# A change to a kernel

A Trainium2 kernel in Tile. Each change is traced through the code before it is run; then its result is given, and at the end why.

## The inputs

The reference program's inputs, by name, type and shape:

~~~text
L0_attn_hidden_states: float32 [8, 256, 256]
L0_attn_Wq: float32 [2048, 256]
L0_attn_Wk: float32 [2048, 256]
L0_attn_Wv: float32 [4096, 256]
L0_attn_Wo: float32 [256, 4096]
L0_attn_Wq_conv: float32 [2048, 128, 4]
L0_attn_bq_conv: float32 [2048]
L0_attn_Wk_conv: float32 [2048, 128, 4]
L0_attn_bk_conv: float32 [2048]
L0_attn_Wg: float32 [16, 256]
L0_attn_bg: float32 [16]
L0_attn_Wb: float32 [16, 256]
L0_attn_bb: float32 [16]
L0_ffn_gate_w: float32 [256, 7]
L0_ffn_expert_bias: float32 [7]
L0_ffn_shared_w1: float32 [1, 256, 256]
L0_ffn_shared_w2: float32 [1, 128, 256]
L0_ffn_routed_w1: float32 [7, 256, 256]
L0_ffn_routed_w2: float32 [7, 128, 256]
L1_attn_w_qkv: float32 [768, 256]
L1_attn_w_swiglu: float32 [2048, 256]
L1_attn_w_out: float32 [256, 1024]
L1_ffn_gate_w: float32 [8, 256]
L1_ffn_w1: float32 [8, 176, 256]
L1_ffn_w2: float32 [8, 176, 256]
L1_ffn_w3: float32 [8, 256, 176]
L1_ffn_sw1: float32 [352, 256]
L1_ffn_sw2: float32 [352, 256]
L1_ffn_sw3: float32 [256, 352]
L2_attn_wq: float32 [256, 256]
L2_attn_bq: float32 [256]
L2_attn_wk: float32 [256, 256]
L2_attn_bk: float32 [256]
L2_attn_wv: float32 [256, 256]
L2_attn_bv: float32 [256]
L2_attn_wo: float32 [256, 256]
L2_attn_bo: float32 [256]
L2_ffn_Wsh_up: float32 [2, 256, 128]
L2_ffn_Wsh_down: float32 [2, 128, 256]
L2_ffn_Wrt_up: float32 [16, 256, 128]
L2_ffn_Wrt_down: float32 [16, 128, 256]
L2_ffn_W_router: float32 [256, 16]
L3_attn_Wq: float32 [16, 256]
L3_attn_Wk: float32 [16, 256]
L3_attn_Wog: float32 [256, 256]
L3_attn_Wig: float32 [256, 256]
L3_attn_g_weight: float32 [256]
L3_ffn_W_router: float32 [8, 256]
L3_ffn_W_sgate: float32 [1, 256]
L3_ffn_Ws_gate_up: float32 [256, 1408]
L3_ffn_Ws_down: float32 [704, 256]
L3_ffn_We_gate_up: float32 [8, 256, 352]
L3_ffn_We_down: float32 [8, 176, 256]
~~~

## The kernel

This version passes the check below. Parts that the changes do not touch are left out, as marked.

~~~python
from contextlib import ExitStack
import numpy as np
import concourse.bass as bass
import concourse.tile as tile
from concourse import mybir
from concourse._compat import with_exitstack
F32 = mybir.dt.float32
I32 = mybir.dt.int32
AF = mybir.ActivationFunctionType
ALU = mybir.AluOpType
AX = mybir.AxisListType
PSUM = bass.MemoryType.PSUM
DRAM = bass.MemoryType.DRAM
P = 128
B, S, D = 8, 256, 256
T = B * S
NT = T // P
NB = T // 512
KD2 = D // P
CAP = T // 7
NEG = -1.0e30
def _constants():
    c = {}
    i = np.arange(P)
    eye = np.eye(P, dtype=np.float32)
    c["ident"] = eye
    c["triu"] = (i[:, None] <= i[None, :]).astype(np.float32)
    c["ones"] = np.ones((P, P), np.float32)
    c["maskneg"] = np.where(i[None, :] <= i[:, None], 0.0, NEG).astype(np.float32)
    c["blk"] = ((i[:, None] <= i[None, :]) & (i[:, None] // 32 == i[None, :] // 32)).astype(np.float32)
    z = np.zeros((P, P), np.float32)
    c["dinit"] = np.concatenate([eye, z, eye, eye, z, eye], 1)
    first = (np.arange(2 * S) % 32 == 0).astype(np.float32)
    c["first"] = np.broadcast_to(first, (P, 2 * S))
    c["later"] = np.broadcast_to(1.0 - first, (P, 2 * S))
    same = (i[:, None] // NT == i[None, :] // NT).astype(np.float32)
    c["same"] = same
    c["before"] = same * (i[:, None] < i[None, :])
    c["qmask"] = np.where((i[:, None] // 8) % 4 == np.arange(4)[None, :], 1.0 / np.sqrt(np.float32(8)), 0.0)
    for e in (7, 8, 16):
        c[f"prio{e}"] = np.broadcast_to(np.tile(e - np.arange(e), NT), (P, NT * e))
    at, n = {}, 0
    for k, v in c.items():
        at[k] = (n, n + v.shape[1])
        n += v.shape[1]
    return np.concatenate([np.asarray(v, np.float32) for v in c.values()], 1), at
_CONST, _AT = _constants()
def _kmaj(w):
    return np.ascontiguousarray(w.reshape(KD2, P, -1).transpose(1, 0, 2))
def _up(mats, rows):
    out = np.zeros((P, rows // P, len(mats), KD2, P), np.float32)
    for m, w in enumerate(mats):
        full = np.zeros((D, rows), np.float32)
        full[:, : w.shape[1]] = w
        out[:, :, m] = full.reshape(KD2, P, rows // P, P).transpose(1, 2, 0, 3)
    return out
def _down(w, rows):
    full = np.zeros((rows, D), np.float32)
    full[: w.shape[0]] = w
    return np.ascontiguousarray(full.reshape(rows // P, P, D).transpose(1, 0, 2))
def _cols(w, n):
    return np.ascontiguousarray(w.reshape(n, P).T)
def _layout(i):
    g = {k: np.asarray(v) for k, v in i.items()}
    a = {"x": g["L0_attn_hidden_states"].reshape(T, D), "const": _CONST}
    cat = np.concatenate
    up = cat([g["L0_ffn_routed_w1"], g["L0_ffn_shared_w1"]], 0)
    a["f0_up"] = _up(
        [up[:, :, 128:].transpose(1, 0, 2).reshape(D, 1024), up[:, :, :128].transpose(1, 0, 2).reshape(D, 1024)], 1024
    )
    a["f0_dn"] = _down(cat([g["L0_ffn_routed_w2"], g["L0_ffn_shared_w2"]], 0).reshape(1024, D), 1024)
    a["f0_r"] = _kmaj(g["L0_ffn_gate_w"])
    a["f0_b"] = g["L0_ffn_expert_bias"].reshape(1, 7)
    hk = 16
    for n in "qk":
        a[f"a0_{n}"] = np.ascontiguousarray(g[f"L0_attn_W{n}"].reshape(hk, P, KD2, P).transpose(0, 3, 2, 1))
        a[f"a0_c{n}"] = np.ascontiguousarray(g[f"L0_attn_W{n}_conv"].reshape(hk, P, P, 4).transpose(0, 2, 3, 1))
        a[f"a0_b{n}"] = _cols(g[f"L0_attn_b{n}_conv"], hk)
    a["a0_v"] = np.ascontiguousarray(g["L0_attn_Wv"].reshape(hk, 256, KD2, P).transpose(0, 3, 2, 1))
    a["a0_o"] = np.ascontiguousarray(g["L0_attn_Wo"].reshape(D, hk, 2, P).transpose(1, 3, 2, 0))
    a["a0_gb"] = _kmaj(cat([g["L0_attn_Wb"], g["L0_attn_Wg"]], 0).T)
    a["a0_bgb"] = cat([g["L0_attn_bb"], g["L0_attn_bg"]]).reshape(32, 1)
    def rows(w):
        return w.reshape(-1, w.shape[-1]).T
    a["f1_up"] = _up(
        [cat([rows(g["L1_ffn_w1"]), g["L1_ffn_sw1"].T], 1), cat([rows(g["L1_ffn_w2"]), g["L1_ffn_sw2"].T], 1)], 1792
    )
    a["f1_dn"] = _down(cat([g["L1_ffn_w3"].transpose(0, 2, 1).reshape(-1, D), g["L1_ffn_sw3"].T], 0), 1792)
    a["f1_r"] = _kmaj(g["L1_ffn_gate_w"].T)
    a["a1_qkv"] = _kmaj(g["L1_attn_w_qkv"].T)
    sw = g["L1_attn_w_swiglu"]
    a["a1_up"] = _up([sw[1024:].T, sw[:1024].T], 1024)
    a["a1_dn"] = _down(g["L1_attn_w_out"].T, 1024)
    a["f2_up"] = _up([cat([g["L2_ffn_Wrt_up"], g["L2_ffn_Wsh_up"]], 0).transpose(1, 0, 2).reshape(D, 2304)], 2304)
    a["f2_dn"] = _down(cat([g["L2_ffn_Wrt_down"], g["L2_ffn_Wsh_down"]], 0).reshape(2304, D), 2304)
    a["f2_r"] = _kmaj(g["L2_ffn_W_router"])
    for n in "qkvo":
        a[f"a2_{n}"] = _kmaj(g[f"L2_attn_w{n}"].T)
    for n in "qk":
        a[f"a2_b{n}"] = _cols(g[f"L2_attn_b{n}"], 2)
    for n in "vo":
        a[f"a2_b{n}"] = g[f"L2_attn_b{n}"].reshape(1, D)
    ge, gs = g["L3_ffn_We_gate_up"], g["L3_ffn_Ws_gate_up"]
    def both(lo_e, hi_e, lo_s, hi_s):
        return cat([ge[:, :, lo_e:hi_e].transpose(1, 0, 2).reshape(D, -1), gs[:, lo_s:hi_s]], 1)
    a["f3_up"] = _up([both(0, 176, 0, 704), both(176, 352, 704, 1408)], 2176)
    a["f3_dn"] = _down(cat([g["L3_ffn_We_down"].reshape(-1, D), g["L3_ffn_Ws_down"]], 0), 2176)
    a["f3_r"] = _kmaj(cat([g["L3_ffn_W_router"], g["L3_ffn_W_sgate"]], 0).T)
    for n in "qk":
        w = np.zeros((D, 32), np.float32)
        w[:, :16] = g[f"L3_attn_W{n}"].T
        a[f"a3_{n}"] = _kmaj(w)
    a["a3_og"] = _kmaj(g["L3_attn_Wog"].T)
    a["a3_ig"] = _kmaj(g["L3_attn_Wig"].T)
    a["a3_g"] = g["L3_attn_g_weight"].reshape(1, D)
    return {k: np.ascontiguousarray(v) for k, v in a.items()}
class Net:
    def __init__(self, ctx, tc, io):
        self.tc, self.nc, self.io = tc, tc.nc, io
        nc = self.nc
        self.const = ctx.enter_context(tc.tile_pool(name="const", bufs=1))
        self.flow = ctx.enter_context(tc.tile_pool(name="flow", bufs=1))
        self.small = ctx.enter_context(tc.tile_pool(name="small", bufs=2))
        self.dram = ctx.enter_context(tc.tile_pool(name="dram", bufs=2, space=DRAM))
        self.psum = None
        self.x = []
        for i in range(NT):
            t = self.flow.tile([P, D], F32, tag=f"x{i}", name=f"x{i}")
            nc.sync.dma_start(t, io["x"][i * P : (i + 1) * P, :])
            self.x.append(t)
        self.c = {}
        for k in ("ident", "prio7", "prio8", "prio16"):
            self.c[k] = self.constant(self.const, k)
    def constant(self, pool, name):
        lo, hi = _AT[name]
        t = pool.tile([P, hi - lo], F32, tag=f"c_{name}", name=f"c_{name}", bufs=1)
        self.nc.sync.dma_start(t, self.io["const"][:, lo:hi])
        return t
    def load(self, pool, name, parts=1):
        src = self.io[name]
        t = pool.tile(list(src.shape), F32, tag=name, name=name, bufs=1)
        n = src.shape[1]
        step = -(-n // parts)
        for lo in range(0, n, step):
            hi = min(n, lo + step)
            self.nc.sync.dma_start(t[:, lo:hi], src[:, lo:hi])
        return t
    def row(self, pool, name):
        src = self.io[name]
        t = pool.tile([P, src.shape[1]], F32, tag=name, name=name, bufs=1)
        self.nc.sync.dma_start(t, src[0, :].partition_broadcast(P))
        return t
    def bank(self, tag, bufs=2):
        return self.psum.tile([P, 512], F32, tag=tag, name=tag, bufs=bufs)
    def rstd(self, out, var, scale, eps):
        nc = self.nc
        nc.vector.tensor_scalar(out, var, scale, eps, ALU.mult, ALU.add)
        nc.scalar.activation(out, out, AF.Sqrt)
        nc.vector.reciprocal(out, out)
    def to_columns(self, tiles, j):
        nc = self.nc
        hT = self.flow.tile([P, KD2, 512], F32, tag=f"hT{j}", name=f"hT{j}")
        for k in range(KD2):
            ps = self.bank("t")
            for q in range(4):
                nc.tensor.transpose(ps[:, q * P : (q + 1) * P], tiles[q][:, k * P : (k + 1) * P], self.c["ident"])
            (nc.vector.tensor_copy if k == 0 else nc.scalar.copy)(hT[:, k, :], ps)
        return hT
    def normed(self, keep=None):
        nc = self.nc
        out = []
        for j in range(NB):
            mv = self.small.tile([P, 4, 2], F32, tag="mv", name="mv")
            for q in range(4):
                st = self.small.tile([P, 6], F32, tag="st", name="st")
                nc.vector.bn_stats(st, self.x[4 * j + q])
                nc.vector.bn_aggr(mv[:, q, :], st)
            rs = self.small.tile([P, 4], F32, tag="rs", name="rs")
            self.rstd(rs, mv[:, :, 1], 1.0, 1e-5)
            tiles = []
            for q in range(4):
                if keep is None:
                    h = self.small.tile([P, D], F32, tag="h", name="h", bufs=5)
                else:
                    h = keep.tile([P, D], F32, tag=f"h{4 * j + q}", name=f"h{4 * j + q}")
                nc.vector.tensor_scalar(h, self.x[4 * j + q], mv[:, q, 0:1], rs[:, q : q + 1], ALU.subtract, ALU.mult)
                tiles.append(h)
            if keep is None:
                out.append(self.to_columns(tiles, j))
            else:
                out.append(tiles)
        return out
    def logits(self, pool, hT, wr):
        nc = self.nc
        n = wr.shape[2]
        ps = self.bank("t")
        for i in range(NT):
            for k in range(KD2):
                nc.tensor.matmul(
                    ps[:, i * n : (i + 1) * n],
                    lhsT=hT[i // 4][:, k, (i % 4) * P : (i % 4 + 1) * P],
                    rhs=wr[:, k, :],
                    start=(k == 0),
                    stop=(k == KD2 - 1),
                )
        lg = pool.tile([P, NT, n], F32, tag="lg", name="lg")
        nc.vector.tensor_copy(lg, ps[:, : NT * n].rearrange("p (i e) -> p i e", e=n))
        return lg
    def softmax(self, pool, lg, e):
        nc = self.nc
        m = pool.tile([P, NT], F32, tag="r_m", name="r_m")
        nc.vector.tensor_reduce(m, lg, AX.X, ALU.max)
        p = pool.tile([P, NT, e], F32, tag="r_p", name="r_p")
        nc.vector.tensor_tensor(p, lg, m.unsqueeze(2).to_broadcast([P, NT, e]), ALU.subtract)
        nc.scalar.activation(p, p, AF.Exp)
        s = pool.tile([P, NT], F32, tag="r_s", name="r_s")
        nc.vector.tensor_reduce(s, p, AX.X, ALU.add)
        nc.vector.reciprocal(s, s)
        nc.vector.tensor_tensor(p, p, s.unsqueeze(2).to_broadcast([P, NT, e]), ALU.mult)
        return p
    def top2(self, pool, p, e, out):
        nc = self.nc
        prio = self.c[f"prio{e}"].rearrange("p (i e) -> p i e", e=e)
        full = [P, NT, e]
        sel = []
        cur = p
        for n in range(2):
            m = pool.tile([P, NT], F32, tag="r_m", name="r_m")
            nc.vector.tensor_reduce(m, cur, AX.X, ALU.max)
            eq = pool.tile(full, F32, tag=f"r_eq{n}", name=f"r_eq{n}")
            nc.vector.tensor_tensor(eq, cur, m.unsqueeze(2).to_broadcast(full), ALU.is_equal)
            nc.vector.tensor_tensor(eq, eq, prio, ALU.mult)
            nc.vector.tensor_reduce(m, eq, AX.X, ALU.max)
            nc.vector.tensor_tensor(eq, eq, m.unsqueeze(2).to_broadcast(full), ALU.is_equal)
            sel.append(eq)
            if n == 0:
                cur = pool.tile(full, F32, tag="r_cur", name="r_cur")
                nc.vector.scalar_tensor_tensor(cur, eq, -2.0, p, ALU.mult, ALU.add)
        nc.vector.tensor_tensor(sel[0], sel[0], sel[1], ALU.add)
        nc.vector.tensor_tensor(out.rearrange("p e i -> p i e"), sel[0], p, ALU.mult)
    def rows_of(self, pool, w, n):
        nc = self.nc
        out = []
        for lo in range(0, n * NT, P):
            r = min(P, n * NT - lo)
            ps = self.bank("t")
            nc.tensor.transpose(ps[:r, :P], w[:, lo : lo + r], self.c["ident"])
            t = pool.tile([P, P], F32, tag="r_rows", name="r_rows")
            nc.vector.tensor_copy(t[:r, :], ps[:r, :P])
            out.append((lo, r, t))
        return out
    def by_token(self, rows, n):
        d = self.dram.tile([n * NT, P], F32, tag="wt", name="wt")
        for lo, r, t in rows:
            self.nc.sync.dma_start(d[lo : lo + r, :], t[:r, :])
        return d.rearrange("(e i) t -> e (i t)", i=NT)
    def glu(self, pool, hT, up, dn, func, weights=None, scale=1.0):
        for j in range(NB):
            self.glu_block(pool, hT[j], j, up, dn, func, weights, scale)
    def glu_block(self, pool, hT, j, up, dn, func, weights, scale):
        nc = self.nc
        nch, nm = up.shape[1], up.shape[2]
        mids = []
        for c in range(nch):
            ps = []
            for m in range(nm):
                t = self.bank("up", 4)
                for k in range(KD2):
                    nc.tensor.matmul(t, lhsT=up[:, c, m, k, :], rhs=hT[:, k, :], start=(k == 0), stop=(k == KD2 - 1))
                ps.append(t)
            mid = pool.tile([P, 512], F32, tag="mid", name="mid", bufs=nch + 4)
            ws = weights(c) if weights else []
            if nm == 1:
                nc.scalar.activation(mid, ps[0], func)
            else:
                act = pool.tile([P, 512], F32, tag="act", name="act", bufs=3)
                nc.scalar.activation(act, ps[0], func)
                nc.vector.tensor_tensor(mid, act, ps[1], ALU.mult)
            if ws:
                wb = pool.tile([P, 512], F32, tag="wb", name="wb", bufs=4)
                for lo, hi, row in ws:
                    nc.sync.dma_start(wb[lo:hi, :], row[j * 512 : (j + 1) * 512].partition_broadcast(hi - lo))
                nc.gpsimd.tensor_tensor(mid, mid, wb, ALU.mult)
            mids.append(mid)
        for q in range(4):
            i = 4 * j + q
            y = self.bank("y")
            for c in range(nch):
                nc.tensor.matmul(
                    y[:, :D], lhsT=mids[c][:, q * P : (q + 1) * P], rhs=dn[:, c, :], start=(c == 0), stop=(c == nch - 1)
                )
            nc.vector.scalar_tensor_tensor(self.x[i], y[:, :D], scale, self.x[i], ALU.mult, ALU.add)
def _moe_rows(d, e, width, shared=None):
    def of(c):
        out, lo = [], 0
        while lo < P:
            n = (c * P + lo) // width
            if n >= e:
                if shared is not None:
                    out.append((lo, P, shared))
                break
            hi = min(P, (n + 1) * width - c * P)
            out.append((lo, hi, d[n, :]))
            lo = hi
        return out
    return of
def ffn0(net, w):
    nc, tc = net.nc, net.tc
    with tc.tile_pool(name="f0", bufs=2, reuse_waits="tile") as pool:
        hT = net.normed()
        E, R = 7, 7 * NT
        lg = net.logits(pool, hT, w["f0_r"])
        nc.vector.tensor_tensor(lg, lg, w["f0_b"].unsqueeze(1).to_broadcast([P, NT, E]), ALU.add)
        aff = pool.tile([P, NT, E], F32, tag="aff", name="aff")
        nc.scalar.activation(aff, lg, AF.Sigmoid)
        score = pool.tile([P, E, NT], F32, tag="score", name="score")
        net.top2(pool, aff, E, score)
        sc = net.rows_of(pool, score.rearrange("p e i -> p (e i)"), E)[0][2][:R, :]
        thr = pool.tile([R, 1], F32, tag="thr", name="thr", bufs=1)
        cand = pool.tile([R, 1], F32, tag="cand", name="cand", bufs=1)
        junk = pool.tile([R, P], F32, tag="junk", name="junk", bufs=1)
        nc.vector.memset(thr, 0.0)
        def total(cnt, m):
            ps = net.bank("t")
            nc.tensor.matmul(ps[:R, 0:1], lhsT=w[m][:R, :R], rhs=cnt, start=True, stop=True)
            return ps[:R, 0:1]
        for bit in range(29, -1, -1):
            nc.vector.tensor_scalar(cand.bitcast(I32), thr.bitcast(I32), 1 << bit, None, ALU.bitwise_or)
            cnt = pool.tile([R, 1], F32, tag="cnt", name="cnt")
            nc.vector.tensor_scalar(junk, sc, cand[:, 0:1], None, ALU.is_ge, ALU.add, accum_out=cnt)
            hit = pool.tile([R, 1], F32, tag="hit", name="hit")
            nc.vector.scalar_tensor_tensor(hit, total(cnt, "same"), CAP - 0.5, cand, ALU.is_ge, ALU.mult)
            nc.vector.tensor_tensor(thr, thr, hit, ALU.max)
        above = pool.tile([R, P], F32, tag="above", name="above", bufs=1)
        equal = pool.tile([R, P], F32, tag="equal", name="equal", bufs=1)
        n_above = pool.tile([R, 1], F32, tag="n_above", name="n_above", bufs=1)
        n_equal = pool.tile([R, 1], F32, tag="n_equal", name="n_equal", bufs=1)
        nc.vector.tensor_scalar(above, sc, thr[:, 0:1], None, ALU.is_gt, ALU.add, accum_out=n_above)
        nc.vector.tensor_scalar(equal, sc, thr[:, 0:1], None, ALU.is_equal, ALU.add, accum_out=n_equal)
        room = pool.tile([R, 1], F32, tag="room", name="room", bufs=1)
        nc.vector.tensor_scalar(room, total(n_above, "same"), -1.0, float(CAP), ALU.mult, ALU.add)
        before = pool.tile([R, 1], F32, tag="before_n", name="before_n", bufs=1)
        nc.vector.tensor_copy(before, total(n_equal, "before"))
        rank = pool.tile([R, P], F32, tag="rank", name="rank", bufs=1)
# ... lines 345 to 348 left out
        wt = pool.tile([R, P], F32, tag="wt_sb", name="wt_sb", bufs=1)
# ... lines 350 to 352 left out
def attn0(net):
    nc, tc = net.nc, net.tc
    HK = 16
    with tc.tile_pool(name="a0", bufs=2, reuse_waits="tile") as pool:
        hT = net.normed()
# ... lines 358 to 361 left out
        gb = pool.tile([32, T], F32, tag="gb", name="gb", bufs=1)
# ... lines 363 to 367 left out
        gd = net.dram.tile([32, T], F32, tag="gd", name="gd")
        nc.sync.dma_start(gd, gb)
        dec = pool.tile([HK, B, 384], F32, tag="dec", name="dec", bufs=1)
# ... lines 371 to 375 left out
        dd = net.dram.tile([HK, B * 384], F32, tag="dd", name="dd")
        nc.sync.dma_start(dd, dec.rearrange("p b t -> p (b t)"))
        pads = []
        for n in range(4):
            t = pool.tile([P, 2, 259], F32, tag=f"pad{n}", name=f"pad{n}", bufs=1)
            nc.gpsimd.memset(t, 0.0)
            pads.append(t)
        for h in range(HK):
            ws = {}
            for n in ("q", "k", "cq", "ck", "v", "o"):
                src = net.io[f"a0_{n}"]
                t = pool.tile(list(src.shape[1:]), F32, tag=f"w{n}", name=f"w{n}")
                nc.sync.dma_start(t, src[h])
                ws[n] = t
            for j in range(NB):
                dbc = pool.tile([P, 768], F32, tag="dbc", name="dbc")
                nc.sync.dma_start(dbc, dd[h, j * 768 : (j + 1) * 768].partition_broadcast(P))
                gbc = pool.tile([P, 512], F32, tag="gbc", name="gbc")
                nc.sync.dma_start(gbc, gd[HK + h, j * 512 : (j + 1) * 512].partition_broadcast(P))
                decay = pool.tile([P, 768], F32, tag="decay", name="decay")
                nc.vector.tensor_tensor_scan(decay, dbc, dinit, 0.0, ALU.mult, ALU.add)
                cols = {}
                for n in "qk":
# ... lines 399 to 414 left out
                    t = pool.tile([P, 512], F32, tag=f"{n}T", name=f"{n}T")
                    nc.scalar.activation(t, pc, AF.Silu, bias=bias[n][:, h : h + 1])
                    cols[n] = t
                v = pool.tile([P, 4, 256], F32, tag="v", name="v")
# ... lines 419 to 431 left out
                for b in range(2):
# ... lines 433 to 441 left out
                    att = pool.tile([P, 384], F32, tag="att", name="att", bufs=3)
# ... lines 443 to 452 left out
                    oT = pool.tile([P, 2, 256], F32, tag="oT", name="oT", bufs=3)
# ... lines 454 to 456 left out
                    for u in range(2):
                        i = 4 * j + 2 * b + u
                        y = net.bank("y")
                        for vb in range(2):
# ... lines 461 to 466 left out
                            )
                        nc.vector.tensor_tensor(net.x[i], y[:, :D], net.x[i], ALU.add)
def ffn1(net, w):
    with net.tc.tile_pool(name="f1", bufs=2, reuse_waits="tile") as pool:
        hT = net.normed()
        E = 8
        lg = net.logits(pool, hT, w["f1_r"])
        p = net.softmax(pool, lg, E)
        comb = pool.tile([P, E, NT], F32, tag="comb", name="comb")
        net.top2(pool, p, E, comb)
        d = net.by_token(net.rows_of(pool, comb.rearrange("p e i -> p (e i)"), E), E)
        net.glu(pool, hT, w["f1_up"], w["f1_dn"], AF.Silu, _moe_rows(d, E, 176), 0.5)
def attn1(net):
    nc, tc = net.nc, net.tc
    EPS = 1.1920929e-07
    with tc.tile_pool(name="a1", bufs=2, reuse_waits="tile") as pool:
        wqkv = net.load(pool, "a1_qkv", parts=2)
        up = net.load(pool, "a1_up", parts=4)
        dn = net.load(pool, "a1_dn", parts=2)
        triu = net.constant(pool, "triu")
        ones = net.constant(pool, "ones")
        with tc.tile_pool(name="a1k", bufs=1, reuse_waits="tile") as keep:
            rows = net.normed(keep)
            qkv, rr = [], []
            for j in range(NB):
                ss = pool.tile([P, 4], F32, tag="ss", name="ss")
                scaled = []
                for q in range(4):
                    h, x = rows[j][q], net.x[4 * j + q]
                    nc.gpsimd.tensor_tensor(x, x, h, ALU.add)
                    junk = pool.tile([P, D], F32, tag="junk", name="junk")
                    nc.scalar.activation(junk, h, AF.Square, accum_out=ss[:, q : q + 1])
                net.rstd(ss, ss, 1.0 / D, EPS)
                for q in range(4):
                    h = pool.tile([P, D], F32, tag="hr", name="hr", bufs=5)
# ... lines 502 to 504 left out
                r = keep.tile([P, 8], F32, tag=f"r{j}", name=f"r{j}")
                for q in range(4):
                    t = keep.tile([P, 768], F32, tag=f"qkv{4 * j + q}", name=f"qkv{4 * j + q}")
# ... lines 508 to 518 left out
                    for n in range(2):
                        junk = pool.tile([P, D], F32, tag="junk", name="junk")
# ... lines 521 to 528 left out
            for j in range(NB):
                outs = []
                last = None
                for q in range(4):
                    i = 4 * j + q
                    t, r = qkv[i], rr[j]
                    w = pool.tile([P, 2, D], F32, tag="w", name="w", bufs=3)
                    nc.scalar.activation(w[:, 1, :], t[:, D : 2 * D], AF.Exp, scale=r[:, 4 + q : 5 + q])
                    eq = pool.tile([P, D], F32, tag="eq", name="eq")
# ... lines 538 to 548 left out
                    y = pool.tile([P, D], F32, tag="yv", name="yv", bufs=5)
                    nc.vector.tensor_tensor(y, cum[:, :D], eq, ALU.mult)
                    outs.append(y)
                yT.append(net.to_columns(outs, j))
        with tc.tile_pool(name="a1g", bufs=2, reuse_waits="tile") as mids:
            net.glu(mids, yT, up, dn, AF.Silu)
def ffn2(net, w):
    with net.tc.tile_pool(name="f2", bufs=2, reuse_waits="tile") as pool:
        hT = net.normed()
        E = 16
        lg = net.logits(pool, hT, w["f2_r"])
        p = net.softmax(pool, lg, E)
        comb = pool.tile([P, E, NT], F32, tag="comb", name="comb")
        net.top2(pool, p, E, comb)
        d = net.by_token(net.rows_of(pool, comb.rearrange("p e i -> p (e i)"), E), E)
        net.glu(pool, hT, w["f2_up"], w["f2_dn"], AF.Gelu, _moe_rows(d, E, P), 0.5)
def attn2(net):
    nc, tc = net.nc, net.tc
    NH, HD = 32, 8
    with tc.tile_pool(name="a2", bufs=2, reuse_waits="tile") as pool:
        hT = net.normed()
        wt = {n: net.load(pool, f"a2_{n}") for n in "qkvo"}
# ... lines 571 to 574 left out
        for j in range(NB):
            qx = pool.tile([P, 2, 4, 512], F32, tag="qx", name="qx")
            kT = pool.tile([P, 2, 512], F32, tag="kT", name="kT")
# ... lines 578 to 594 left out
            v = pool.tile([P, 4, D], F32, tag="v", name="v")
# ... lines 596 to 606 left out
            def scores(b, u, c, r, sums):
# ... lines 608 to 610 left out
                ps = net.psum.tile([P, 4, 256], F32, tag="sc", name="sc", bufs=2)
# ... lines 612 to 621 left out
                mx = pool.tile([P, 4], F32, tag="mx", name="mx", bufs=3)
                nc.vector.tensor_reduce(mx, ps[:, :, :ns], AX.X, ALU.max, negate=True)
                pt = pool.tile([P, 4, 256], F32, tag="pt", name="pt", bufs=3)
# ... lines 625 to 633 left out
            def values(b, u, c, r, pt, po):
                h0 = 16 * c + 4 * r
                pT = []
                for sb in range(u + 1):
                    tp = net.bank("t")
                    for n in range(4):
                        nc.tensor.transpose(
                            tp[:, n * P : (n + 1) * P], pt[:, n, sb * P : (sb + 1) * P], net.c["ident"]
                        )
                    t = pool.tile([P, 512], F32, tag="pT", name="pT", bufs=4)
                    nc.vector.tensor_copy(t, tp)
                    pT.append(t)
                for n in range(4):
                    hs = slice((h0 + n) * HD, (h0 + n + 1) * HD)
                    for sb in range(u + 1):
                        nc.tensor.matmul(
                            po[:, hs],
                            lhsT=pT[sb][:, n * P : (n + 1) * P],
                            rhs=v[:, 2 * b + sb, hs],
                            start=(sb == 0),
                            stop=(sb == u),
                        )
            def finish(b, u, sums, po):
                i = 4 * j + 2 * b + u
                nc.vector.reciprocal(sums, sums)
                o = pool.tile([P, NH, HD], F32, tag="o", name="o")
                nc.vector.tensor_tensor(
                    o,
                    po[:, :D].rearrange("p (h d) -> p h d", d=HD),
                    sums.unsqueeze(2).to_broadcast([P, NH, HD]),
                    ALU.mult,
                )
                of = o.rearrange("p h d -> p (h d)")
                tp = net.bank("t")
                for k in range(KD2):
                    nc.tensor.transpose(tp[:, k * P : (k + 1) * P], of[:, k * P : (k + 1) * P], net.c["ident"])
                oT = pool.tile([P, 256], F32, tag="oT", name="oT")
                nc.scalar.copy(oT, tp[:, :256])
                y = net.bank("y")
                for k in range(KD2):
                    nc.tensor.matmul(
                        y[:, :D], lhsT=oT[:, k * P : (k + 1) * P], rhs=wt["o"][:, k, :], start=(k == 0), stop=(k == 1)
                    )
                nc.gpsimd.tensor_tensor(net.x[i], net.x[i], bo, ALU.add)
                nc.vector.tensor_tensor(net.x[i], y[:, :D], net.x[i], ALU.add)
            before = None
            for b in range(2):
                for u in range(2):
                    sums = pool.tile([P, NH], F32, tag="sums", name="sums")
                    po = net.bank("y")
                    for c in range(2):
                        for r in range(4):
                            pt = scores(b, u, c, r, sums)
                            if before:
                                values(*before[0])
                                if before[1]:
                                    finish(*before[1])
                            before = (b, u, c, r, pt, po), (b, u, sums, po) if c == 1 and r == 3 else None
            values(*before[0])
            finish(*before[1])
def ffn3(net, w):
    nc = net.nc
    with net.tc.tile_pool(name="f3", bufs=2, reuse_waits="tile") as pool:
        hT = net.normed()
        E = 8
        lg = net.logits(pool, hT, w["f3_r"])
        comb = pool.tile([P, E + 1, NT], F32, tag="comb", name="comb")
        nc.scalar.activation(comb[:, E, :], lg[:, :, E], AF.Sigmoid)
        p = net.softmax(pool, lg[:, :, :E], E)
        net.top2(pool, p, E, comb[:, :E, :])
        d = net.by_token(net.rows_of(pool, comb.rearrange("p e i -> p (e i)"), E + 1), E + 1)
        net.glu(pool, hT, w["f3_up"], w["f3_dn"], AF.Silu, _moe_rows(d, E, 176, d[E, :]), 0.5)
def attn3(net):
    nc, tc = net.nc, net.tc
    CH = 32
    NC = S // CH
    with (
        tc.tile_pool(name="a3", bufs=2, reuse_waits="tile") as pool,
        tc.tile_pool(name="a3k", bufs=1, reuse_waits="tile") as keep,
    ):
# ... lines 714 to 717 left out
        first, later = net.constant(keep, "first"), net.constant(keep, "later")
        rows = net.normed(keep)
        hT = [net.to_columns(rows[j], j) for j in range(NB)]
        full = [P, 2, S]
        q = keep.tile(full, F32, tag="q", name="q")
        k = keep.tile(full, F32, tag="k", name="k")
# ... lines 724 to 737 left out
        flat = "p g t -> p (g t)"
        a = keep.tile(full, F32, tag="a", name="a")
        nc.scalar.activation(a, k, AF.Sigmoid, scale=-1.0)
        a1 = keep.tile(full, F32, tag="a1", name="a1")
        nc.gpsimd.tensor_tensor(a1.rearrange(flat), a.rearrange(flat), first, ALU.mult)
        nc.vector.tensor_tensor(a.rearrange(flat), a.rearrange(flat), later, ALU.mult)
        pr = keep.tile(full, F32, tag="pr", name="pr")
# ... lines 745 to 760 left out
        for g in range(2):
            for u in range(2):
                ps = net.bank("t")
                nc.tensor.transpose(ps[:, :P], ku[:, g, u * P : (u + 1) * P], net.c["ident"])
                t = keep.tile([P, P], F32, tag=f"kuT{g}{u}", name=f"kuT{g}{u}")
                nc.vector.tensor_copy(t, ps[:, :P])
                kuT[g, u] = t
        def tile_of(b, u):
            return rows[b // 2][2 * (b % 2) + u]
        state = {}
        zero = keep.tile([P, D], F32, tag="zero", name="zero")
        nc.gpsimd.memset(zero, 0.0)
        for g in range(2):
            state[g, 0] = zero
            for c in range(NC - 1):
# ... lines 776 to 782 left out
                s = keep.tile([P, D], F32, tag=f"s{g}{c}", name=f"s{g}{c}")
# ... lines 784 to 789 left out
        o = keep.tile([P, NT, D], F32, tag="o", name="o")
        ss = keep.tile([P, NT], F32, tag="ss", name="ss")
        for b in range(B):
# ... lines 793 to 798 left out
            att = pool.tile([P, 2, P], F32, tag="att", name="att")
# ... lines 800 to 802 left out
            for u in range(2):
# ... lines 804 to 815 left out
                junk = pool.tile([P, D], F32, tag="junk", name="junk")
                nc.scalar.activation(junk, o[:, i, :], AF.Square, accum_out=ss[:, i : i + 1])
        net.rstd(ss, ss, 1.0 / D, 1e-5)
        for i in range(NT):
            tp = net.bank("t")
            for kk in range(KD2):
                nc.tensor.transpose(tp[:, kk * P : (kk + 1) * P], o[:, i, kk * P : (kk + 1) * P], net.c["ident"])
            oT = pool.tile([P, 256], F32, tag="oT", name="oT")
# ... lines 824 to 835 left out
            sg = pool.tile([P, D], F32, tag="sg", name="sg")
            nc.scalar.activation(sg, go[:, :D], AF.Silu)
            rm = pool.tile([P, D], F32, tag="rm", name="rm")
# ... lines 839 to 841 left out
FFNS, ATTNS = (ffn0, ffn1, ffn2, ffn3), (attn0, attn1, attn2, attn3)
@with_exitstack
def kernel_body(ctx: ExitStack, tc: tile.TileContext, io, out: bass.AP):
    nc = tc.nc
    net = Net(ctx, tc, io)
    for layer in range(4):
        with tc.tile_pool(name=f"l{layer}", bufs=1, reuse_waits="tile") as pool:
            n = f"f{layer}"
            w = {f"{n}_r": net.load(pool, f"{n}_r")}
            if layer == 0:
                w["f0_b"] = net.row(pool, "f0_b")
                w["same"] = net.constant(pool, "same")
                w["before"] = net.constant(pool, "before")
            w[f"{n}_up"] = net.load(pool, f"{n}_up", parts=4)
            w[f"{n}_dn"] = net.load(pool, f"{n}_dn", parts=2)
            for step in range(3):
                with tc.tile_pool(name="psum", bufs=2, space=PSUM, reuse_waits="tile") as net.psum:
                    if step == 1:
                        ATTNS[layer](net)
                    else:
                        FFNS[layer](net, w)
    for i in range(NT):
        nc.sync.dma_start(out[i * P : (i + 1) * P, :], net.x[i])
def kernel(**inputs):
# ... lines 866 to 870 left out
    for name, a in _layout(inputs).items():
        arrays[f"in_{name}_dram"] = a
        io[name] = nc.dram_tensor(f"in_{name}_dram", a.shape, mybir.dt.from_np(a.dtype), kind="ExternalInput").ap()
    out = nc.dram_tensor("out_0_dram", (T, D), F32, kind="ExternalOutput").ap()
# ... lines 875 to 879 left out
~~~

## The check

Each version is built for the chip and then run in the instruction-level simulator with its race detector on. The run must end, and the outputs must be finite and agree with the reference within bounds. A version can fail by a data race, a semaphore race, a deadlock, NaN or inf, wrong values, a read of memory that it has not written, or a refusal by the build. The simulator fills memory that was never written with NaN and refuses most reads of bytes that still belong to an earlier tile. Tile gives a tile its slot at its first write; tiles of one tag take their slots in the order in which the code first writes them, while other ready work may be reordered; a deadlock over slots is found when the kernel is built.

## Change 1, to the kernel above

~~~diff
--- before.py
+++ after.py
@@ -19,6 +19,7 @@
 KD2 = D // P
 CAP = T // 7
 NEG = -1.0e30
+TILES = {e: (2 * T + e * (P - 1)) // P for e in (8, 16)}
 def _constants():
     c = {}
     i = np.arange(P)
@@ -37,6 +38,11 @@
     c["same"] = same
     c["before"] = same * (i[:, None] < i[None, :])
     c["qmask"] = np.where((i[:, None] // 8) % 4 == np.arange(4)[None, :], 1.0 / np.sqrt(np.float32(8)), 0.0)
+    c["below"] = (i[:, None] < i[None, :]).astype(np.float32)
+    c["steps"] = np.broadcast_to(128.0 * np.arange(16), (P, 16))
+    for e in (8, 16):
+        c[f"keep{e}"] = np.broadcast_to(np.tile(np.arange(NT) > 0, e), (P, e * NT))
+        c[f"slot{e}"] = np.broadcast_to(np.repeat(np.arange(TILES[e]), e), (P, TILES[e] * e))
     for e in (7, 8, 16):
         c[f"prio{e}"] = np.broadcast_to(np.tile(e - np.arange(e), NT), (P, NT * e))
     at, n = {}, 0
@@ -58,6 +64,11 @@
     full = np.zeros((rows, D), np.float32)
     full[: w.shape[0]] = w
     return np.ascontiguousarray(full.reshape(rows // P, P, D).transpose(1, 0, 2))
+def _experts(mats):
+    w = np.concatenate(mats, 2)
+    return np.ascontiguousarray(w.reshape(w.shape[0], KD2, P, -1).transpose(2, 0, 1, 3))
+def _experts_down(w, n):
+    return np.ascontiguousarray(w.reshape(w.shape[0], n, -1, D).transpose(2, 0, 1, 3))
 def _cols(w, n):
     return np.ascontiguousarray(w.reshape(n, P).T)
 def _layout(i):
@@ -80,19 +91,19 @@
     a["a0_o"] = np.ascontiguousarray(g["L0_attn_Wo"].reshape(D, hk, 2, P).transpose(1, 3, 2, 0))
     a["a0_gb"] = _kmaj(cat([g["L0_attn_Wb"], g["L0_attn_Wg"]], 0).T)
     a["a0_bgb"] = cat([g["L0_attn_bb"], g["L0_attn_bg"]]).reshape(32, 1)
-    def rows(w):
-        return w.reshape(-1, w.shape[-1]).T
-    a["f1_up"] = _up(
-        [cat([rows(g["L1_ffn_w1"]), g["L1_ffn_sw1"].T], 1), cat([rows(g["L1_ffn_w2"]), g["L1_ffn_sw2"].T], 1)], 1792
-    )
-    a["f1_dn"] = _down(cat([g["L1_ffn_w3"].transpose(0, 2, 1).reshape(-1, D), g["L1_ffn_sw3"].T], 0), 1792)
+    a["f1_eup"] = _experts([g["L1_ffn_w1"].transpose(0, 2, 1), g["L1_ffn_w2"].transpose(0, 2, 1)])
+    a["f1_edn"] = _experts_down(g["L1_ffn_w3"].transpose(0, 2, 1), 2)
+    a["f1_up"] = _up([g["L1_ffn_sw1"].T, g["L1_ffn_sw2"].T], 384)
+    a["f1_dn"] = _down(g["L1_ffn_sw3"].T, 384)
     a["f1_r"] = _kmaj(g["L1_ffn_gate_w"].T)
     a["a1_qkv"] = _kmaj(g["L1_attn_w_qkv"].T)
     sw = g["L1_attn_w_swiglu"]
     a["a1_up"] = _up([sw[1024:].T, sw[:1024].T], 1024)
     a["a1_dn"] = _down(g["L1_attn_w_out"].T, 1024)
-    a["f2_up"] = _up([cat([g["L2_ffn_Wrt_up"], g["L2_ffn_Wsh_up"]], 0).transpose(1, 0, 2).reshape(D, 2304)], 2304)
-    a["f2_dn"] = _down(cat([g["L2_ffn_Wrt_down"], g["L2_ffn_Wsh_down"]], 0).reshape(2304, D), 2304)
+    a["f2_eup"] = _experts([g["L2_ffn_Wrt_up"]])
+    a["f2_edn"] = _experts_down(g["L2_ffn_Wrt_down"], 1)
+    a["f2_up"] = _up([g["L2_ffn_Wsh_up"].transpose(1, 0, 2).reshape(D, 256)], 256)
+    a["f2_dn"] = _down(g["L2_ffn_Wsh_down"].reshape(256, D), 256)
     a["f2_r"] = _kmaj(g["L2_ffn_W_router"])
     for n in "qkvo":
         a[f"a2_{n}"] = _kmaj(g[f"L2_attn_w{n}"].T)
@@ -101,10 +112,10 @@
     for n in "vo":
         a[f"a2_b{n}"] = g[f"L2_attn_b{n}"].reshape(1, D)
     ge, gs = g["L3_ffn_We_gate_up"], g["L3_ffn_Ws_gate_up"]
-    def both(lo_e, hi_e, lo_s, hi_s):
-        return cat([ge[:, :, lo_e:hi_e].transpose(1, 0, 2).reshape(D, -1), gs[:, lo_s:hi_s]], 1)
-    a["f3_up"] = _up([both(0, 176, 0, 704), both(176, 352, 704, 1408)], 2176)
-    a["f3_dn"] = _down(cat([g["L3_ffn_We_down"].reshape(-1, D), g["L3_ffn_Ws_down"]], 0), 2176)
+    a["f3_eup"] = _experts([ge])
+    a["f3_edn"] = _experts_down(g["L3_ffn_We_down"], 2)
+    a["f3_up"] = _up([gs[:, :704], gs[:, 704:]], 768)
+    a["f3_dn"] = _down(g["L3_ffn_Ws_down"], 768)
     a["f3_r"] = _kmaj(cat([g["L3_ffn_W_router"], g["L3_ffn_W_sgate"]], 0).T)
     for n in "qk":
         w = np.zeros((D, 32), np.float32)
@@ -123,6 +134,13 @@
         self.small = ctx.enter_context(tc.tile_pool(name="small", bufs=2))
         self.dram = ctx.enter_context(tc.tile_pool(name="dram", bufs=2, space=DRAM))
         self.psum = None
+        self.uid = 0
+        self.sent = self.dram.tile([max(TILES.values()) * P, D], F32, tag="sent", name="sent", bufs=1)
+        self.back = self.dram.tile([max(TILES.values()) * P, D], F32, tag="back", name="back", bufs=1)
+        zero = self.const.tile([P, D], F32, tag="zero", name="zero")
+        nc.vector.memset(zero, 0.0)
+        for s in range(max(TILES.values())):
+            nc.gpsimd.dma_start(self.sent[s * P : (s + 1) * P, :], zero)
         self.x = []
         for i in range(NT):
             t = self.flow.tile([P, D], F32, tag=f"x{i}", name=f"x{i}")
@@ -254,10 +272,185 @@
         for lo, r, t in rows:
             self.nc.sync.dma_start(d[lo : lo + r, :], t[:r, :])
         return d.rearrange("(e i) t -> e (i t)", i=NT)
+    def route(self, pool, lg, e, const):
+        nc = self.nc
+        full = [P, NT, e]
+        n = TILES[e]
+        p = self.softmax(pool, lg, e)
+        prio = self.c[f"prio{e}"].rearrange("p (i e) -> p i e", e=e)
+        wt = pool.tile([P, 2, NT], F32, tag="r_wt", name="r_wt", bufs=1)
+        sel = pool.tile([P, 2, NT, e], F32, tag="r_sel", name="r_sel", bufs=1)
+        m = pool.tile([P, NT], F32, tag="r_m", name="r_m")
+        cur = p
+        for k in range(2):
+            eq = sel[:, k]
+            nc.vector.tensor_reduce(wt[:, k, :], cur, AX.X, ALU.max)
+            nc.vector.tensor_tensor(eq, cur, wt[:, k, :].unsqueeze(2).to_broadcast(full), ALU.is_equal)
+            nc.vector.tensor_tensor(eq, eq, prio, ALU.mult)
+            nc.vector.tensor_reduce(m, eq, AX.X, ALU.max)
+            nc.vector.tensor_tensor(eq, eq, m.unsqueeze(2).to_broadcast(full), ALU.is_equal)
+            if k == 0:
+                cur = pool.tile(full, F32, tag="r_cur", name="r_cur", bufs=1)
+                nc.vector.scalar_tensor_tensor(cur, eq, -2.0, p, ALU.mult, ALU.add)
+        both = pool.tile(full, F32, tag="r_both", name="r_both", bufs=1)
+        nc.vector.tensor_tensor(both, sel[:, 0], sel[:, 1], ALU.add)
+        flat = both.rearrange("p i e -> p (i e)")
+        total, before = self.bank("t"), self.bank("t")
+        nc.tensor.matmul(total[:, : NT * e], lhsT=const["ones"], rhs=flat, start=True, stop=True)
+        nc.tensor.matmul(before[:, : NT * e], lhsT=const["below"], rhs=flat, start=True, stop=True)
+        by_e = total[:, : NT * e].rearrange("p (i e) -> p e i", e=e)
+        cnt = pool.tile([P, e], F32, tag="r_cnt", name="r_cnt", bufs=1)
+        nc.vector.tensor_reduce(cnt, by_e, AX.X, ALU.add)
+        over = pool.tile([P, e, 16], F32, tag="r_over", name="r_over", bufs=1)
+        nc.vector.tensor_tensor(
+            over, cnt.unsqueeze(2).to_broadcast([P, e, 16]), const["steps"].unsqueeze(1).to_broadcast([P, e, 16]), ALU.is_gt
+        )
+        tiles = pool.tile([P, e], F32, tag="r_tiles", name="r_tiles", bufs=1)
+        nc.vector.tensor_reduce(tiles, over, AX.X, ALU.add)
+        end = pool.tile([P, e], F32, tag="r_end", name="r_end", bufs=1)
+        nc.vector.tensor_tensor_scan(end, const["ones"][:, :e], tiles, 0.0, ALU.mult, ALU.add)
+        add = pool.tile([P, e, NT], F32, tag="r_add", name="r_add", bufs=1)
+        nc.vector.tensor_copy(add[:, :, 1:], by_e[:, :, : NT - 1])
+        nc.vector.tensor_tensor(add[:, :, 0], end, tiles, ALU.subtract)
+        nc.vector.tensor_scalar(add[:, :, 0], add[:, :, 0], float(P), None, ALU.mult)
+        at = pool.tile([P, e, NT], F32, tag="r_at", name="r_at", bufs=1)
+        nc.vector.tensor_tensor_scan(
+            at.rearrange("p e i -> p (e i)"), const[f"keep{e}"], add.rearrange("p e i -> p (e i)"), 0.0, ALU.mult, ALU.add
+        )
+        pos = pool.tile(full, F32, tag="r_pos", name="r_pos", bufs=1)
+        nc.vector.tensor_tensor(
+            pos, at.rearrange("p e i -> p i e"), before[:, : NT * e].rearrange("p (i e) -> p i e", e=e), ALU.add
+        )
+        nc.vector.tensor_tensor(sel, sel, pos.unsqueeze(1).to_broadcast([P, 2, NT, e]), ALU.mult)
+        slot_f = pool.tile([P, 2, NT], F32, tag="r_slot_f", name="r_slot_f", bufs=1)
+        nc.vector.tensor_reduce(slot_f, sel, AX.X, ALU.add)
+        slot = pool.tile([P, 2, NT], I32, tag="r_slot", name="r_slot", bufs=1)
+        nc.vector.tensor_copy(slot, slot_f)
+        past = pool.tile([1, n, e], F32, tag="r_past", name="r_past", bufs=1)
+        nc.vector.tensor_tensor(
+            past,
+            end[0:1].unsqueeze(1).to_broadcast([1, n, e]),
+            const[f"slot{e}"][0:1].rearrange("p (s e) -> p s e", e=e),
+            ALU.is_le,
+        )
+        which_f = pool.tile([1, n], F32, tag="r_which_f", name="r_which_f", bufs=1)
+        nc.vector.tensor_reduce(which_f, past, AX.X, ALU.add)
+        nc.vector.tensor_scalar(which_f, which_f, float(e - 1), None, ALU.min)
+        which = pool.tile([1, n], I32, tag="r_which", name="r_which", bufs=1)
+        nc.vector.tensor_copy(which, which_f)
+        nc.vector.tensor_scalar(wt, wt, 0.5, None, ALU.mult)
+        return slot, wt, which
+    def experts(self, pool, rows, hT, lg, e, w, n, width, func, const, shared):
+        nc, tc = self.nc, self.tc
+        slot, wt, which = self.route(pool, lg, e, const)
+        up, dn = w[f"{n}_eup"], w[f"{n}_edn"]
+        two = up.shape[3] == 2 * width
+        parts, r = dn.shape[2], dn.shape[0]
+        nt = TILES[e]
+        sent, back = self.sent[: nt * P, :], self.back[: nt * P, :]
+        group = f"{n}{self.uid}"
+        self.uid += 1
+        for i in range(NT):
+            for k in range(2):
+                ins = nc.gpsimd.indirect_dma_start(
+                    out=sent,
+                    out_offset=bass.IndirectOffsetOnAxis(ap=slot[:, k, i : i + 1], axis=0),
+                    in_=rows[i],
+                    in_offset=None,
+                )
+                tc.declare_no_dep(ins.ins, group=group, reason="distinct slots")
+                tc.add_to_no_dep_group(group, ins.ins)
+        for j in range(NB):
+            shared(j)
+        G = 4
+        got, hs, mids, acts, whiches = {}, {}, {}, {}, {}
+        def fetch(s):
+            if s % G == 0:
+                q = min(G, nt - s)
+                t = pool.tile([P, G, D], F32, tag="got", name="got", bufs=3)
+                nc.sync.dma_start(t[:, :q, :], sent[s * P : (s + q) * P, :].rearrange("(q p) d -> p q d", p=P))
+                for u in range(q):
+                    got[s + u] = t[:, u, :]
+        def turn(s):
+            ps = self.bank("t")
+            for k in range(KD2):
+                nc.tensor.transpose(ps[:, k * P : (k + 1) * P], got[s][:, k * P : (k + 1) * P], self.c["ident"])
+            t = pool.tile([P, KD2, P], F32, tag="hs", name="hs", bufs=3)
+            nc.vector.tensor_copy(t, ps[:, : KD2 * P].rearrange("p (k t) -> p k t", k=KD2))
+            hs[s] = t
+        def expert_of(s):
+            if s % 8 == 0:
+                q = min(8, nt - s)
+                _, values = nc.values_load_multi_w_load_instructions(
+                    which[0:1, s : s + q],
+                    engines=[mybir.EngineType.PE],
+                    min_val=0,
+                    max_val=e - 1,
+                    skip_runtime_bounds_check_because="a count of experts, at most e - 1",
+                )
+                for u in range(q):
+                    whiches[s + u] = values[u]
+            return whiches[s]
+        def first(s):
+            x = expert_of(s)
+            ps = self.bank("up", 4)
+            ncol = up.shape[3]
+            for k in range(KD2):
+                nc.tensor.matmul(
+                    ps[:, :ncol], lhsT=hs[s][:, k, :], rhs=up[:, bass.ds(x, 1), k, :], start=(k == 0), stop=(k == KD2 - 1)
+                )
+            mid = pool.tile([P, width], F32, tag="emid", name="emid", bufs=3)
+            if two:
+                act = pool.tile([P, width], F32, tag="eact", name="eact", bufs=3)
+                nc.scalar.activation(act, ps[:, :width], func)
+                nc.vector.tensor_tensor(mid, act, ps[:, width:ncol], ALU.mult)
+            else:
+                nc.scalar.activation(mid, ps[:, :width], func)
+            mids[s] = mid
+        def flip(s):
+            ps = self.bank("t")
+            for c in range(parts):
+                nc.tensor.transpose(ps[:r, c * P : (c + 1) * P], mids[s][:, c * r : (c + 1) * r], self.c["ident"])
+            t = pool.tile([r, parts, P], F32, tag="midT", name="midT", bufs=3)
+            nc.scalar.copy(t, ps[:r, : parts * P].rearrange("p (c t) -> p c t", c=parts))
+            acts[s] = t
+        def second(s):
+            x = whiches[s]
+            y = self.bank("y")
+            for c in range(parts):
+                nc.tensor.matmul(
+                    y[:, :D], lhsT=acts[s][:, c, :], rhs=dn[:, bass.ds(x, 1), c, :], start=(c == 0), stop=(c == parts - 1)
+                )
+            t = pool.tile([P, D], F32, tag="res", name="res", bufs=4)
+            nc.vector.tensor_copy(t, y[:, :D])
+            nc.sync.dma_start(back[s * P : (s + 1) * P, :], t)
+        for s in range(nt + 3):
+            if s == 0:
+                fetch(0)
+            if s + 4 < nt:
+                fetch(s + 4)
+            if s < nt:
+                turn(s)
+            if 0 <= s - 1 < nt:
+                first(s - 1)
+            if 0 <= s - 2 < nt:
+                flip(s - 2)
+            if 0 <= s - 3 < nt:
+                second(s - 3)
+        for i in range(NT):
+            for k in range(2):
+                t = pool.tile([P, D], F32, tag="mine", name="mine", bufs=6)
+                nc.gpsimd.indirect_dma_start(
+                    out=t,
+                    out_offset=None,
+                    in_=back,
+                    in_offset=bass.IndirectOffsetOnAxis(ap=slot[:, k, i : i + 1], axis=0),
+                )
+                nc.vector.scalar_tensor_tensor(self.x[i], t, wt[:, k, i : i + 1], self.x[i], ALU.mult, ALU.add)
     def glu(self, pool, hT, up, dn, func, weights=None, scale=1.0):
         for j in range(NB):
             self.glu_block(pool, hT[j], j, up, dn, func, weights, scale)
-    def glu_block(self, pool, hT, j, up, dn, func, weights, scale):
+    def glu_block(self, pool, hT, j, up, dn, func, weights, scale, gate=None):
         nc = self.nc
         nch, nm = up.shape[1], up.shape[2]
         mids = []
@@ -289,7 +482,8 @@
                 nc.tensor.matmul(
                     y[:, :D], lhsT=mids[c][:, q * P : (q + 1) * P], rhs=dn[:, c, :], start=(c == 0), stop=(c == nch - 1)
                 )
-            nc.vector.scalar_tensor_tensor(self.x[i], y[:, :D], scale, self.x[i], ALU.mult, ALU.add)
+            by = scale if gate is None else gate[:, i : i + 1]
+            nc.vector.scalar_tensor_tensor(self.x[i], y[:, :D], by, self.x[i], ALU.mult, ALU.add)
 def _moe_rows(d, e, width, shared=None):
     def of(c):
         out, lo = [], 0
@@ -466,16 +660,26 @@
                                 stop=(vb == 1),
                             )
                         nc.vector.tensor_tensor(net.x[i], y[:, :D], net.x[i], ALU.add)
+def sparse(net, w, n, e, width, func, gated=False):
+    nc = net.nc
+    with (
+        net.tc.tile_pool(name=n, bufs=2, reuse_waits="tile") as pool,
+        net.tc.tile_pool(name=f"{n}k", bufs=1, reuse_waits="tile") as keep,
+    ):
+        const = {k: net.constant(keep, k) for k in ("ones", "below", "steps", f"keep{e}", f"slot{e}")}
+        rows = net.normed(keep)
+        hT = [net.to_columns(rows[j], j) for j in range(NB)]
+        lg = net.logits(pool, hT, w[f"{n}_r"])
+        gate = None
+        if gated:
+            gate = keep.tile([P, NT], F32, tag="sgate", name="sgate")
+            nc.scalar.activation(gate, lg[:, :, e], AF.Sigmoid)
+            nc.vector.tensor_scalar(gate, gate, 0.5, None, ALU.mult)
+        def shared(j):
+            net.glu_block(pool, hT[j], j, w[f"{n}_up"], w[f"{n}_dn"], func, None, 0.5, gate)
+        net.experts(pool, [t for r in rows for t in r], hT, lg[:, :, :e], e, w, n, width, func, const, shared)
 def ffn1(net, w):
-    with net.tc.tile_pool(name="f1", bufs=2, reuse_waits="tile") as pool:
-        hT = net.normed()
-        E = 8
-        lg = net.logits(pool, hT, w["f1_r"])
-        p = net.softmax(pool, lg, E)
-        comb = pool.tile([P, E, NT], F32, tag="comb", name="comb")
-        net.top2(pool, p, E, comb)
-        d = net.by_token(net.rows_of(pool, comb.rearrange("p e i -> p (e i)"), E), E)
-        net.glu(pool, hT, w["f1_up"], w["f1_dn"], AF.Silu, _moe_rows(d, E, 176), 0.5)
+    sparse(net, w, "f1", 8, 176, AF.Silu)
 def attn1(net):
     nc, tc = net.nc, net.tc
     EPS = 1.1920929e-07
@@ -553,15 +757,7 @@
         with tc.tile_pool(name="a1g", bufs=2, reuse_waits="tile") as mids:
             net.glu(mids, yT, up, dn, AF.Silu)
 def ffn2(net, w):
-    with net.tc.tile_pool(name="f2", bufs=2, reuse_waits="tile") as pool:
-        hT = net.normed()
-        E = 16
-        lg = net.logits(pool, hT, w["f2_r"])
-        p = net.softmax(pool, lg, E)
-        comb = pool.tile([P, E, NT], F32, tag="comb", name="comb")
-        net.top2(pool, p, E, comb)
-        d = net.by_token(net.rows_of(pool, comb.rearrange("p e i -> p (e i)"), E), E)
-        net.glu(pool, hT, w["f2_up"], w["f2_dn"], AF.Gelu, _moe_rows(d, E, P), 0.5)
+    sparse(net, w, "f2", 16, P, AF.Gelu)
 def attn2(net):
     nc, tc = net.nc, net.tc
     NH, HD = 32, 8
@@ -692,17 +888,7 @@
             values(*before[0])
             finish(*before[1])
 def ffn3(net, w):
-    nc = net.nc
-    with net.tc.tile_pool(name="f3", bufs=2, reuse_waits="tile") as pool:
-        hT = net.normed()
-        E = 8
-        lg = net.logits(pool, hT, w["f3_r"])
-        comb = pool.tile([P, E + 1, NT], F32, tag="comb", name="comb")
-        nc.scalar.activation(comb[:, E, :], lg[:, :, E], AF.Sigmoid)
-        p = net.softmax(pool, lg[:, :, :E], E)
-        net.top2(pool, p, E, comb[:, :E, :])
-        d = net.by_token(net.rows_of(pool, comb.rearrange("p e i -> p (e i)"), E + 1), E + 1)
-        net.glu(pool, hT, w["f3_up"], w["f3_dn"], AF.Silu, _moe_rows(d, E, 176, d[E, :]), 0.5)
+    sparse(net, w, "f3", 8, 176, AF.Silu, gated=True)
 def attn3(net):
     nc, tc = net.nc, net.tc
     CH = 32
@@ -854,6 +1040,9 @@
                 w["before"] = net.constant(pool, "before")
             w[f"{n}_up"] = net.load(pool, f"{n}_up", parts=4)
             w[f"{n}_dn"] = net.load(pool, f"{n}_dn", parts=2)
+            if layer:
+                w[f"{n}_eup"] = net.load(pool, f"{n}_eup", parts=4)
+                w[f"{n}_edn"] = net.load(pool, f"{n}_edn", parts=2)
             for step in range(3):
                 with tc.tile_pool(name="psum", bufs=2, space=PSUM, reuse_waits="tile") as net.psum:
                     if step == 1:
~~~

### Trace

**1. Inventory, in diff order.**
- `TILES`: 5112//128 = 39 for e=8, and 6128//128 = 47 for e=16.
- `_constants`: adds `below`, `steps`, `keep{e}`, `slot{e}`.
- `_layout`: expert weights move to `_eup`/`_edn`; the old `_up`/`_dn` keep only the shared part.
- `Net.__init__`: DRAM tiles `sent` and `back` [6016,256], SBUF `zero`, 47 zero-fill DMAs.
- `route`: tags r_*, two "t" banks, outputs `slot`, `wt`, `which`.
- `experts`: scatter, shared block, pipeline over tags got/hs/emid/eact/midT/res and banks t/up/y, then gather.
- `glu_block`: optional per-token `gate`.
- `sparse` replaces ffn1, ffn2 and ffn3; `kernel_body` loads `_eup`/`_edn` for layers 1 to 3.

**2. Do the weight layouts agree with their use?** f1 `_experts` receives [8,256,176] twice, giving [8,256,352] and then [128,8,2,352]; `two` is 352 == 2*176, true. f3's `ge` has gate in columns 0:176 and up in 176:352, the order `both` used. f2 gives [128,16,2,128] and `two` false. Down for f1 and f3 is [88,8,2,256], so r=88, parts=2; f2 gives [128,16,1,256]. The row of chunk c is c*88+p, and `flip` transposes `mids[s][:, c*r:(c+1)*r]`, the same split. Shared widths 384, 256 and 768 are the old row totals less 1408, 2048 and 1408. The layouts agree.

**3. Are the slot numbers right?** `below`[k,m] = k<m as `lhsT` gives, for token m, the number of earlier tokens of that expert in tile i. `ones` gives the totals. `steps` holds 0, 128, …, 1920, so `is_gt` and the sum give ceil(cnt/128): cnt 0 gives 0, 128 gives 1, 129 gives 2, 2048 gives 16. `end` is the running sum. `add[:, :, 0]` becomes (end-tiles)*128, and `add[e,i]` for i≥1 is tile i-1's total. `keep{e}` is 0 at i=0 and 1 after it, e-major as `at` is, so the scan restarts per expert. For i=1 it gives base+total[0], correct. Counts are small integers, exact in fp32, and the int32 copy is exact.

**4. Can a slot exceed the buffers?** The sum of ceil(c/128) is at most (4096+127e)/128, floored to 39 or 47. Sixteen experts thus end by row 6016. `past` counts experts with end<=s; unused tiles give e, and `ALU.min` with e-1 clamps it. The register index stays in range.

**5. Top two.** At k=0 `wt` is the maximum, `eq` is made one-hot through `prio`, and `cur` = p-2*eq. At k=1 the maximum is the second probability. The in-place multiply by `pos` comes after `both` has read `sel`; both touch the same tile, so the dependency is tracked. `m` is rewritten, with its reader between the writes. The outcome is the old selection.

**6. PSUM.** `total` and `before` take both "t" slots while live; logits' bank was read by the copy into `lg`. At e=16 each uses 256 columns, or 1 KiB. The tags take t 2 + up 4 + y 2 = 8 banks. `pos` has one PSUM input, `before`; the other is SBUF `at`. No GpSimd compute operand is in PSUM. The expert matmul has 352 columns, within 512. Each k chain starts with `start=(k == 0)` and closes before another chain begins in that bank.

**7. Is anything in `sent` unwritten when read?** `fetch` reads all 39 or 47 tiles, padding rows included. The loop `for s in range(max(TILES.values()))` zero-fills all 6016 rows before any scatter. Later layers leave older rows, finite ones. Padding rows are computed row by row and never gathered. `back` is stored by `second(s)` for every s<nt before the gathers read `back`.

**8. Scatter without dependencies.** Each of the 32 scatters has 128 distinct slots, and two scatters never share one: position is unique per expert, and one token's two choices are different experts. The Trainium skill's DMA page warns that duplicate indices within one scatter lose writes, and that same-queue DMAs are unordered; with no duplicate row, order among the scatters is immaterial. Group names "f10", "f11", "f22" and so on are distinct, and a second FFN's scatter stays ordered after the first one's reads. The zero fill and the `fetch` reads are outside the group, so their dependencies remain. Whether the race check accepts the declaration for a whole-`sent` access pattern is not settled by a printed line; the actual rows are disjoint.

**9. Software pipeline, nt=39.** At s=0: fetch(0), fetch(4), turn(0). At s=1: turn(1), first(0), loading experts 0..7. At s=2: flip(0). At s=3: second(0). At s=8, fetch(12) is the fourth `got` tile and needs group 0's slot, whose last reader was turn(3). At s=9, first(8) loads a fresh set while second(6) still uses `whiches[6]`; the dictionary keeps both sets, so this rests on separate registers. The last group, 36, has q=3 and only three slices are read. s=41 runs second(38). `hs`, `emid` and `midT` each have one or two live tiles in 3 slots. No slot wait points to later code.

**10. Partial partitions.** `midT` is [88,2,128], filled from `ps[:r]`, both transposes having written those 88 rows. `dn` has 88 partitions. Contraction is over 88 on both sides and reads no unwritten row. `past` has both inputs starting at partition 0, so the two-quadrant hazard does not arise.

**11. Does layer 1 attention still fit?** Old weights 28672+14336 = 43008; new 6144+3072+22528+16384 = 48128. Visible sum in bytes: const 3520, flow 32768, small about 5312, l1 48192, a1 fixed 31744, a1 rotating 20544 (ss 64, junk 2048, hr 5120, w 6144, eq 2048, yv 5120), a1k 65664. The total is 207744 against about 212,800, leaving about 5,100. Parts of attn1 are left out, so an unseen tile could eat this. Layer 2 weights stay 36864, and layer 3 falls from 52224 to 51200.

**12. Scales.** `wt` is halved, the shared block uses 0.5 and `gate` is halved sigmoid. Applying the gate after the linear down projection equals applying it to `mid`. `glu` still passes seven arguments with gate None.

**13. Dynamic operand.** `up[:, bass.ds(x, 1), k, :]` keeps a unit dimension: [128,1,352] against the [128,352] output, equal counts. The dynamic step is along the free dimension, so partition rules hold. `which` is written by Vector and loaded on PE, the engine that uses the value.

**14. Weighing.** No printed line leads to a fault. The remaining risks are the undeclared order among scatters, register supply for the expert values, and 5 KiB of slack in layer 1 attention. The riskiest new access is the scatter into `sent`; distinct `pos` values from `before` plus `at` close its overlap, and the zero-fill loop closes its padding. The forecast is that the version passes.

Verdict before the run: it passes the check (chance of passing: 71 in 100).

### Result

The version passed the check. It also gave the right result on a Trainium2 chip.

## Why change 1 passed

A near version produced NaN or inf:

~~~text
NonfiniteError: sent_8095 has 7424 nan elements, 5.6640625%
~~~

From that version to this one:

~~~diff
--- before.py
+++ after.py
@@ -136,4 +136,10 @@
         self.psum = None
         self.uid = 0
+        self.sent = self.dram.tile([max(TILES.values()) * P, D], F32, tag="sent", name="sent", bufs=1)
+        self.back = self.dram.tile([max(TILES.values()) * P, D], F32, tag="back", name="back", bufs=1)
+        zero = self.const.tile([P, D], F32, tag="zero", name="zero")
+        nc.vector.memset(zero, 0.0)
+        for s in range(max(TILES.values())):
+            nc.gpsimd.dma_start(self.sent[s * P : (s + 1) * P, :], zero)
         self.x = []
         for i in range(NT):
@@ -342,6 +348,5 @@
         parts, r = dn.shape[2], dn.shape[0]
         nt = TILES[e]
-        sent = self.dram.tile([nt * P, D], F32, tag="sent", name="sent", bufs=1)
-        back = self.dram.tile([nt * P, D], F32, tag="back", name="back", bufs=1)
+        sent, back = self.sent[: nt * P, :], self.back[: nt * P, :]
         group = f"{n}{self.uid}"
         self.uid += 1
~~~

The easiest place to break is the padding. `route` rounds each expert's rows up to whole 128-row tiles, and tiles may follow the last expert. The scatters write only 4096 rows, two per token, while `fetch` reads all `nt * P` rows: 4992 for e=8, 6016 for e=16.

The lines that keep it right are `nc.vector.memset(zero, 0.0)` and the loop `nc.gpsimd.dma_start(self.sent[s * P : (s + 1) * P, :], zero)`. They fill all 6016 rows of a `sent` allocated once. Later calls slice that same tile, so its padding holds zeros or older finite rows.

The near version made `sent` anew in each call and had no fill. Its message counts 7424 NaN elements at 5.6640625%, hence 131072 elements: one four-tile `fetch` of 512 rows by 256. The NaN elements equal 29 full rows, likely unwritten padding in that read.

Those rows are never gathered, but the simulator rejects the non-finite read. The code shows the unwritten rows; the rule that never-written memory is NaN comes from the checker. What such rows would do on a chip was not run. Scatter slots stay disjoint because `pos` adds a per-expert base, earlier tile totals and `before`.

The trace in hindsight. The forecast was right. Step 7 decided it: the zero fill covers every fetched row. Step 11 is false at "layer 3 falls from 52224 to 51200": new weights are 12288 + 6144 + 22528 + 16384 = 57344 bytes, so layer 3 rises by 5120. Step 12 is false at "`glu` still passes seven arguments": it passes eight, `pool` to `scale`, and leaves `gate` None. Step 11 also rested on left-out attention lines, and step 9 on separate registers for the expert values. The pass settles, for this build and check, the space, the register supply and the acceptance of the scatter group.

To carry over. When a change packs rows into padded tiles through a scatter and then reads whole tiles, compare the rows written with the rows read, and find the fill that covers the padding before the first read, even where padding results are never gathered.
